# First version of a fused GroupNorm and linear-attention residual kernel: five hand-synchronised engine streams over 16 images, with split float32r matmuls

A Trainium2 kernel in raw Bass, reviewed for correctness before it was run.

## The reference

~~~python
import numpy as np
import jax
import jax.numpy as jnp
def _softmax(x, axis=-1):
    return jax.nn.softmax(x, axis=axis)
def _gelu(x):
    return jax.nn.gelu(x, approximate=True)
def _silu(x):
    return jax.nn.silu(x)
def _sigmoid(x):
    return jax.nn.sigmoid(x)
def _layernorm(x, axis=-1, eps=1e-5):
    m = jnp.mean(x, axis=axis, keepdims=True)
    v = jnp.var(x, axis=axis, keepdims=True)
    return (x - m) / jnp.sqrt(v + eps)
def _scatter_add(tgt, idx, src, axis=0):
    return tgt.at[idx].add(src)
def _segment_sum(src, seg, n):
    return jax.ops.segment_sum(src, seg, n)
kernel_name = 'mk_conv_preact_d1_conv_nchw512_98533f'
def setup_inputs(seed: int = 0):
    np.random.seed(seed)
    _w = jnp.asarray
    def _rec_inputs():
        import jax
        import jax.numpy as jnp
        _gk = jax.random.key(seed)
        x = -0.000125 + 0.9999 * jax.random.normal(jax.random.fold_in(_gk, 1), (16, 512, 64, 64), jnp.float32)
        return x
    x = _rec_inputs()
    def _L0_conv_setup():
        import jax, jax.numpy as jnp
        import numpy as np
        B, C, H, W = (16, 512, 64, 64)
        D = C // 8
        key = jax.random.key(seed)
        ks = jax.random.split(key, 8)
        s = 0.02
        x = jax.random.normal(ks[0], (B, C, H, W), dtype=jnp.float32)
        Wq = jax.random.normal(ks[1], (D, C), dtype=jnp.float32) * s
        bq = jnp.zeros((D,), dtype=jnp.float32)
        Wk = jax.random.normal(ks[2], (D, C), dtype=jnp.float32) * s
        bk = jnp.zeros((D,), dtype=jnp.float32)
        Wv = jax.random.normal(ks[3], (C, C), dtype=jnp.float32) * s
        bv = jnp.zeros((C,), dtype=jnp.float32)
        gamma = jnp.full((1,), 0.5, dtype=jnp.float32)
        return {'x': x, 'Wq': Wq, 'bq': bq, 'Wk': Wk, 'bk': bk, 'Wv': Wv, 'bv': bv, 'gamma': gamma}
    _L0_conv_all = _L0_conv_setup()
    _L0_conv_in = {k: v for k, v in _L0_conv_all.items() if k in ('Wq', 'bq', 'Wk', 'bk', 'Wv', 'bv', 'gamma', )}
    del _L0_conv_all
    return {
        "x": x,
        "L0_conv_Wq": _L0_conv_in["Wq"],
        "L0_conv_bq": _L0_conv_in["bq"],
        "L0_conv_Wk": _L0_conv_in["Wk"],
        "L0_conv_bk": _L0_conv_in["bk"],
        "L0_conv_Wv": _L0_conv_in["Wv"],
        "L0_conv_bv": _L0_conv_in["bv"],
        "L0_conv_gamma": _L0_conv_in["gamma"],
    }
def reference(x, L0_conv_Wq, L0_conv_bq, L0_conv_Wk, L0_conv_bk, L0_conv_Wv, L0_conv_bv, L0_conv_gamma):
    import jax
    import jax.numpy as jnp
    def _L0_conv_ref(x, Wq, bq, Wk, bk, Wv, bv, gamma):
        import jax, jax.numpy as jnp
        import numpy as np
        B, C, H, W = (16, 512, 64, 64)
        D = C // 8
        b, c, h, w = x.shape
        n = h * w
        xf = x.reshape(b, c, n)
        q = jnp.einsum('bcn,dc->bdn', xf, Wq) + bq[None, :, None]
        k = jnp.einsum('bcn,dc->bdn', xf, Wk) + bk[None, :, None]
        v = jnp.einsum('bcn,oc->bon', xf, Wv) + bv[None, :, None]
        vk = jnp.einsum('bcn,bdn->bcd', v, k)
        out = jnp.einsum('bcd,bdn->bcn', vk, q)
        out = out.reshape(b, c, h, w)
        return gamma * out + x
    def _gn(v, G=32, eps=1e-5):
        B_, C_, H_, W_ = v.shape
        g = v.reshape(B_, G, C_ // G, H_, W_)
        m = jnp.mean(g, axis=(2, 3, 4), keepdims=True)
        s = jnp.var(g, axis=(2, 3, 4), keepdims=True)
        return ((g - m) / jnp.sqrt(s + eps)).reshape(v.shape)
    def _ln_c(v, eps=1e-6):
        m = jnp.mean(v, axis=1, keepdims=True)
        s = jnp.var(v, axis=1, keepdims=True)
        return (v - m) / jnp.sqrt(s + eps)
    def _ln_t(v, eps=1e-5):
        m = jnp.mean(v, axis=-1, keepdims=True)
        s = jnp.var(v, axis=-1, keepdims=True)
        return (v - m) / jnp.sqrt(s + eps)
    def _to_tokens(v):
        B_, C_, H_, W_ = v.shape
        return v.reshape(B_, C_, H_ * W_).transpose(0, 2, 1)
    def _from_tokens(t, like):
        B_, C_, H_, W_ = like.shape
        return t.transpose(0, 2, 1).reshape(B_, C_, H_, W_)
    x = x + _L0_conv_ref(_gn(x), L0_conv_Wq, L0_conv_bq, L0_conv_Wk, L0_conv_bk, L0_conv_Wv, L0_conv_bv, L0_conv_gamma)
    return x
_drawn_inputs = setup_inputs
def setup_inputs(seed=0):
    import zlib
    import numpy as np
    out = dict(_drawn_inputs(seed))
    spreads = {'L0_conv_bq': (0.0, 0.1), 'L0_conv_bk': (0.0, 0.1), 'L0_conv_bv': (0.0, 0.1)}
    factors = {}
    for name, (base, spread) in spreads.items():
        noise = np.random.default_rng([zlib.crc32(name.encode()), seed]).standard_normal(out[name].shape)
        drawn = base * np.exp(spread * noise) if base else spread * noise
        out[name] = jnp.asarray(drawn.astype(out[name].dtype))
    for name, factor in factors.items():
        out[name] = (out[name] * factor).astype(out[name].dtype)
    return out
~~~

## The kernel

A first version; none has passed the check yet.

The kernel computes x + gn(x) + gamma·(vk·q) in one pass per image. It folds GroupNorm into the projection weights and rewrites vk as Wv·(Σ y kᵀ) plus a bias term, so v is never formed. The large products Σ x kᵀ and vk·q use float32r with high and low halves to keep fp32 accuracy. Two image buffers form a pipeline: while image p is projected and transposed, image p−1 is finished, stored and replaced by image p+1. Counted semaphores carry all ordering, and a two-bank PSUM ring carries the small matmuls and the output units.

~~~python
import concourse.bass as bass
from concourse import mybir
from contextlib import ExitStack
def bass_groupnorm_linear_attention(
    nc: bass.Bass,
    x: bass.AP,
    Wq: bass.AP,
    bq: bass.AP,
    Wk: bass.AP,
    bk: bass.AP,
    Wv: bass.AP,
    bv: bass.AP,
    gamma: bass.AP,
    out: bass.AP,
):
    f32, f32r = mybir.dt.float32, mybir.dt.float32r
    ALU = mybir.AluOpType
    ACT = mybir.ActivationFunctionType
    P = 128
    IMAGES, C, HEIGHT, WIDTH = x.shape
    N = HEIGHT * WIDTH
    D = Wq.shape[0]
    CC = C // P
    TN = 512
    TILES = N // TN
    CHUNKS = TN // P
    STEPS = TILES * CHUNKS
    GROUP = C // 32
    EPS = 1e-5
    LAG = CHUNKS
    assert 2 * D == P and CC == CHUNKS and IMAGES % 2 == 0
    STEP_SUM = LAG
    STEP_J = LAG + 1
    STEP_VK = LAG + 2
    STEP_OUT = LAG + 3
    UNITS = TILES * CC
    UNITS_AT = [0] * STEPS
    left = UNITS
    for s in range(STEP_OUT, STEPS):
        UNITS_AT[s] = min(2, left)
        left -= UNITS_AT[s]
    UNITS_BEFORE = [sum(UNITS_AT[:s]) for s in range(STEPS + 1)]
    STATS_AT = {min(STEPS - 1, STEP_OUT + 7 + (5 * t) // 2): [] for t in range(TILES)}
    for t in range(TILES):
        STATS_AT[min(STEPS - 1, STEP_OUT + 7 + (5 * t) // 2)].append(t)
    RING_STATS, RING_SMALL, RING_OUT = 4, 2, UNITS
    RING = RING_STATS + RING_SMALL + RING_OUT
    x_v = x.rearrange("b (c p) h w -> b p c (h w)", p=P)
    out_v = out.rearrange("b (c p) h w -> b p c (h w)", p=P)
    ctx = ExitStack()
    with ctx:
        def sb(name, shape, dt=f32):
            return ctx.enter_context(nc.sbuf_tensor(name, shape, dt))
        def pb(name, shape, dt=f32):
            return ctx.enter_context(nc.psum_tensor(name, shape, dt))
        def sem(name):
            return ctx.enter_context(nc.semaphore(name))
        X = [sb(f"X{i}", [P, CC, N]) for i in range(2)]
        q_hl = [sb(f"q_hl{i}", [P, N], f32r) for i in range(2)]
        xT_hi = sb("xT_hi", [P, CHUNKS, C], f32r)
        xT_lo = sb("xT_lo", [P, CHUNKS, C], f32r)
        kT_hl = [sb(f"kT_hl{i}", [P, CHUNKS, P], f32r) for i in range(2)]
        k_row = sb("k_row", [P, TN])
        k_nat = k_row[D:P, :]
        bv_row = k_row[0:1, 0:C]
        W_raw = sb("W_raw", [P, CC, P])
        W_fold = [sb(f"W_fold{i}", [P, CC, P]) for i in range(2)]
        WvT = sb("WvT", [P, CC, C])
        ST = sb("ST", [P, C])
        SC = ST[:, :].rearrange("p (c j) -> p c j", j=P)
        VK_hi = sb("VK_hi", [P, C], f32r)
        VK_lo = sb("VK_lo", [P, C], f32r)
        identity = sb("identity", [P, P])
        fold_halves = sb("fold_halves", [P, P])
        group_mean = sb("group_mean", [P, P])
        ones = sb("ones", [P, P])
        bn = sb("bn", [P, CC, TILES, 6])
        mv = sb("mv", [P, CC, 2])
        dev = sb("dev", [P, CC])
        e2 = sb("e2", [P, CC])
        gvar = sb("gvar", [P, CC])
        root = sb("root", [P, CC])
        r0 = sb("r0", [P, CC])
        r1 = sb("r1", [P, CC])
        beta_mean = sb("beta_mean", [P, CC, 2])
        b_raw = sb("b_raw", [P, 1])
        gamma_col = sb("gamma_col", [P, 1])
        kmean = sb("kmean", [P, 1])
        ksum_rows = sb("ksum_rows", [P, P])
        neg_mean = [sb(f"neg_mean{i}", [P, CC]) for i in range(2)]
        scale_a = [sb(f"scale_a{i}", [P, CC]) for i in range(2)]
        scale_a1 = [sb(f"scale_a1{i}", [P, CC]) for i in range(2)]
        beta = [sb(f"beta{i}", [P, CC]) for i in range(2)]
        b_fold = [sb(f"b_fold{i}", [P, 1]) for i in range(2)]
        ksum_all = [sb(f"ksum_all{i}", [P, P]) for i in range(2)]
        Wv_nat = X[1][:, 0, 0:CC * C].rearrange("p (o c) -> p o c", c=C)
        W_nat = X[1][:, 1, 0:C]
        ps_qk = [pb(f"ps_qk{i}", [P, TN]) for i in range(2)]
        ps_xT = [pb(f"ps_xT{i}", [P, C]) for i in range(2)]
        ps_kT = pb("ps_kT", [P, TN])
        ps_S = pb("ps_S", [P, C])
        ps_ring = [pb(f"ps_ring{i}", [P, TN]) for i in range(2)]
        s_weights = sem("s_weights")
        s_x = [[sem(f"s_x{i}_{t}") for t in range(TILES)] for i in range(2)]
        s_y = [sem(f"s_y{t}") for t in range(TILES)]
        s_const0 = sem("s_const0")
        s_const = sem("s_const")
        s_wt = sem("s_wt")
        s_wc = sem("s_wc")
        s_bn = sem("s_bn")
        s_stat = sem("s_stat")
        s_root = sem("s_root")
        s_fold = sem("s_fold")
        s_proj = sem("s_proj")
        s_xT = sem("s_xT")
        s_kT = sem("s_kT")
        s_S = sem("s_S")
        s_k = sem("s_k")
        s_qhi = sem("s_qhi")
        s_qlo = sem("s_qlo")
        s_kThi = sem("s_kThi")
        s_kTlo = sem("s_kTlo")
        s_xThi = sem("s_xThi")
        s_xTlo = sem("s_xTlo")
        s_sum = sem("s_sum")
        s_ring = sem("s_ring")
        s_free = sem("s_free")
        s_res = sem("s_res")
        block = ctx.enter_context(nc.Block())
        def tile_no(p, t):
            return p * TILES + t
        def step_no(p, s):
            return p * STEPS + s
        def is_int(v):
            return isinstance(v, int)
        def ring_stats(p, k):
            if is_int(p) and p == 0:
                return k
            return p * RING + (RING_STATS - RING) + k
        def ring_small(p, k):
            return ring_stats(p, (0 if is_int(p) and p == IMAGES else RING_STATS) + k)
        def ring_out(p, u):
            return ring_small(p, RING_SMALL + u)
        STAT = 11
        SMALL = 3
        def periods(eng, period):
            period(0, 0)
            with eng.Fori(0, IMAGES // 2 - 1) as it:
                period(it * 2 + 1, 1)
                period(it * 2 + 2, 0)
            period(IMAGES - 1, 1)
            period(IMAGES, 0)
        def wait_count(eng, s, value):
            if not is_int(value) or value > 0:
                eng.wait_ge(s, value)
        @block.sync
        def _(sp):
            sp.dma_start(W_nat[0:D, :], Wq).then_inc(s_weights, 16)
            sp.dma_start(W_nat[D:P, :], Wk).then_inc(s_weights, 16)
            sp.dma_start(Wv_nat, Wv.rearrange("(o p) c -> p o c", p=P)).then_inc(s_weights, 16)
            with nc.allow_non_contiguous_dma(reason="one bias per partition"):
                sp.dma_start(b_raw[0:D, :], bq.rearrange("(p a) -> p a", a=1)).then_inc(s_weights, 16)
                sp.dma_start(b_raw[D:P, :], bk.rearrange("(p a) -> p a", a=1)).then_inc(s_weights, 16)
                sp.dma_start(gamma_col[:, :], gamma.rearrange("(a n) -> a n", a=1).to_broadcast([P, 1]))\
                    .then_inc(s_weights, 16)
            sp.dma_start(bv_row, bv.rearrange("(a n) -> a n", a=1)).then_inc(s_weights, 16)
            def tile(buffer, t):
                return X[buffer][:, :, t * TN:(t + 1) * TN]
            def load(p, buffer, t):
                sp.dma_start(tile(buffer, t), x_v[p, :, :, t * TN:(t + 1) * TN])\
                    .then_inc(s_x[buffer][t], 16)
            for t in range(TILES):
                load(0, 0, t)
            sp.wait_ge(s_wc, CC + 1)
            for t in range(TILES):
                load(1, 1, t)
            def period(p, parity):
                if is_int(p) and p == 0:
                    return
                other = 1 - parity
                loads = not (is_int(p) and p >= IMAGES - 1)
                for t in range(TILES):
                    sp.wait_ge(s_free, ring_out(p, (t + 1) * CC))
                    sp.dma_start(out_v[p - 1, :, :, t * TN:(t + 1) * TN], tile(other, t)).then_inc(s_y[t], 16)
                    if loads and t >= 1:
                        sp.wait_ge(s_y[t - 1], p * 16)
                        load(p + 1, other, t - 1)
                if loads:
                    sp.wait_ge(s_y[TILES - 1], p * 16)
                    load(p + 1, other, TILES - 1)
            periods(sp, period)
            for t in range(TILES):
                sp.wait_ge(s_y[t], IMAGES * 16)
        @block.gpsimd
        def _(pool):
            nc.gpsimd.memset(identity[:, :], 0.0).then_inc(s_const0, 1)
            nc.gpsimd.memset(group_mean[:, :], 1.0 / GROUP).then_inc(s_const0, 1)
            nc.gpsimd.memset(ones[:, :], 1.0).then_inc(s_const0, 1)
            pool.wait_ge(s_const0, 3)
            nc.gpsimd.affine_select(out=identity[:, :], in_=identity[:, :], compare_op=ALU.not_equal, fill=1.0,
                                    base=0, pattern=[[-1, P]], channel_multiplier=1).then_inc(s_const, 1)
            gm = group_mean[:, :].rearrange("p (g c) -> p g c", c=GROUP)
            nc.gpsimd.affine_select(out=gm, in_=gm, compare_op=ALU.is_ge, fill=0.0, base=0,
                                    pattern=[[-GROUP, P // GROUP], [0, GROUP]], channel_multiplier=1)\
                .then_inc(s_const0, 1)
            pool.wait_ge(s_const0, 4)
            nc.gpsimd.affine_select(out=gm, in_=gm, compare_op=ALU.is_ge, fill=0.0, base=GROUP - 1,
                                    pattern=[[GROUP, P // GROUP], [0, GROUP]], channel_multiplier=-1)\
                .then_inc(s_const, 1)
            def period(p, parity):
                if is_int(p) and p == IMAGES:
                    return
                if is_int(p) and p == 0:
                    pool.wait_ge(s_wc, 1)
                pool.wait_ge(s_stat, p * STAT + 9)
                for c in range(CC):
                    nc.gpsimd.tensor_scalar(W_fold[parity][:, c, :], W_raw[:, c, :], scale_a[parity][:, c:c + 1],
                                            1.0, ALU.mult, ALU.mult).then_inc(s_fold, 1)
                pool.wait_ge(s_stat, p * STAT + 10)
                for t in range(TILES):
                    pool.wait_ge(s_proj, tile_no(p, t) + 1)
                    pool.wait_ge(s_xT, step_no(p, (t + 1) * CHUNKS))
                    for c in range(CC):
                        xs = X[parity][:, c, t * TN:(t + 1) * TN]
                        nc.gpsimd.tensor_scalar(xs, xs, scale_a1[parity][:, c:c + 1], beta[parity][:, c:c + 1],
                                                ALU.mult, ALU.add).then_inc(s_res, 1)
            periods(pool, period)
        @block.scalar
        def _(act):
            def tile_out(p, parity, t):
                n = tile_no(p, t)
                bank = ps_qk[t % 2]
                if t == 0:
                    act.wait_ge(s_stat, p * STAT + 11)
                act.wait_ge(s_proj, n + 1)
                wait_count(act, s_kT, n)
                nc.scalar.activation(k_nat, bank[D:P, :], ACT.Identity, bias=b_fold[parity][D:P, :]).then_inc(s_k, 1)
                nc.scalar.activation(q_hl[parity][0:D, t * TN:(t + 1) * TN], bank[0:D, :], ACT.Identity,
                                     bias=b_fold[parity][0:D, :]).then_inc(s_qhi, 1)
            def kT_high(p, t):
                n = tile_no(p, t)
                act.wait_ge(s_kT, n + 1)
                wait_count(act, s_S, (n - 1) * CHUNKS)
                nc.scalar.activation(kT_hl[t % 2][:, :, 0:D], ps_kT[:, 0:CHUNKS * D].rearrange("p (j d) -> p j d", d=D),
                                     ACT.Copy).then_inc(s_kThi, 1)
            def xT_high(p, s):
                g = step_no(p, s)
                act.wait_ge(s_xT, g + 1)
                wait_count(act, s_S, g - LAG + 1)
                nc.scalar.activation(xT_hi[:, s % CHUNKS, :], ps_xT[s % 2][:, :], ACT.Copy).then_inc(s_xThi, 1)
            def period(p, parity):
                tail = is_int(p) and p == IMAGES
                first = is_int(p) and p == 0
                for s in range(LAG if tail else STEPS):
                    t, j = s // CHUNKS, s % CHUNKS
                    if j == 0 and not (first and s == 0):
                        tp, tt, par = (p, t - 1, parity) if t else (p - 1, TILES - 1, 1 - parity)
                        tile_out(tp, par, tt)
                        kT_high(tp, tt)
                    if s == 0 and not tail:
                        act.wait_ge(s_free, ring_stats(p, 1) + 1)
                        nc.scalar.activation(root[:, :], gvar[:, :], ACT.Sqrt).then_inc(s_root, 1)
                    if not tail:
                        xT_high(p, s)
            periods(act, period)
        @block.tensor
        def _(pe):
            def ring(number, k, parts):
                wait_count(pe, s_free, number - 1)
                bank = ps_ring[k % 2]
                for columns, lhsT, rhs, start, stop in parts:
                    last = nc.tensor.matmul(bank[:, columns], lhsT, rhs, start=start, stop=stop)
                last.then_inc(s_ring, 1)
            pe.wait_ge(s_const, 2)
            pe.wait_ge(s_weights, 16 * 7)
            for c in range(CC):
                last = nc.tensor.transpose(ps_xT[0][:, c * P:(c + 1) * P], W_nat[:, c * P:(c + 1) * P],
                                           identity[:, :])
            last.then_inc(s_wt, 1)
            for c in range(CC):
                wait_count(pe, s_wc, c)
                for o in range(CC):
                    last = nc.tensor.transpose(ps_xT[(c + 1) % 2][:, o * P:(o + 1) * P],
                                               Wv_nat[:, o, c * P:(c + 1) * P], identity[:, :])
                last.then_inc(s_wt, 1)
            pe.wait_ge(s_wc, CC + 1)
            def project(p, parity, t, c):
                if c == 0:
                    n = tile_no(p, t)
                    wait_count(pe, s_k, n - 1)
                    wait_count(pe, s_qlo, n - 1)
                if t == 0:
                    pe.wait_ge(s_fold, p * CC + c + 1)
                mm = nc.tensor.matmul(ps_qk[t % 2][:, :], W_fold[parity][:, c, :],
                                      X[parity][:, c, t * TN:(t + 1) * TN], start=(c == 0), stop=(c == CC - 1))
                if c == CC - 1:
                    mm.then_inc(s_proj, 1)
            def transpose_x(p, parity, s):
                g = step_no(p, s)
                wait_count(pe, s_xTlo, g - 1)
                for c in range(CC):
                    last = nc.tensor.transpose(ps_xT[s % 2][:, c * P:(c + 1) * P],
                                               X[parity][:, c, s * P:(s + 1) * P], identity[:, :])
                last.then_inc(s_xT, 1)
            def transpose_k(p, t):
                n = tile_no(p, t)
                pe.wait_ge(s_k, n + 1)
                wait_count(pe, s_kTlo, n)
                for j in range(CHUNKS):
                    last = nc.tensor.transpose(ps_kT[:, j * D:(j + 1) * D], k_nat[:, j * P:(j + 1) * P],
                                               identity[D:P, D:P])
                last.then_inc(s_kT, 1)
            def x_kT(p, s):
                t, j = s // CHUNKS, s % CHUNKS
                if j == 0:
                    pe.wait_ge(s_kTlo, tile_no(p, t) + 1)
                if s == 0:
                    wait_count(pe, s_sum, (p - 1) * SMALL + 1)
                pe.wait_ge(s_xTlo, step_no(p, s) + 1)
                nc.tensor.matmul(ps_S[:, :], kT_hl[t % 2][:, j, :], xT_hi[:, j, :], start=(s == 0), stop=False)
                nc.tensor.matmul(ps_S[:, :], kT_hl[t % 2][:, j, :], xT_lo[:, j, :], start=False,
                                 stop=(s == STEPS - 1)).then_inc(s_S, 1)
            def output_unit(p, other, u):
                t, c = u // CC, u % CC
                if u == 0:
                    pe.wait_ge(s_free, ring_out(p, 0))
                    pe.wait_ge(s_qlo, p * TILES)
                q = q_hl[other][:, t * TN:(t + 1) * TN]
                everything = slice(0, TN)
                ring(ring_out(p, u), u, [(everything, VK_hi[:, c * P:(c + 1) * P], q, True, False),
                                      (everything, VK_lo[:, c * P:(c + 1) * P], q, False, True)])
            def period(p, parity):
                tail = is_int(p) and p == IMAGES
                first = is_int(p) and p == 0
                other = 1 - parity
                for s in range(STEPS):
                    t, j = s // CHUNKS, s % CHUNKS
                    if not tail:
                        if s == 0:
                            pe.wait_ge(s_stat, p * STAT + 1)
                            ring(ring_stats(p, 0), 0, [(slice(0, CC), group_mean[:, :], mv[:, :, 0], True, True)])
                        if s == 2:
                            project(p, parity, 0, 0)
                            project(p, parity, 0, 1)
                        if s >= 2:
                            project(p, parity, t, j)
                    if j == 0 and not (first and s == 0) and s < (LAG if tail else STEPS):
                        transpose_k(*((p, t - 1) if t else (p - 1, TILES - 1)))
                    if not tail:
                        transpose_x(p, parity, s)
                        if s == 0:
                            pe.wait_ge(s_stat, p * STAT + 4)
                            ring(ring_stats(p, 1), 1, [(slice(0, CC), group_mean[:, :], e2[:, :], True, True)])
                    if s == STEP_J and not first:
                        pe.wait_ge(s_sum, (p - 1) * SMALL + 1)
                        ring(ring_small(p, 0), 0, [(slice(c * P, (c + 1) * P), ST[:, c * P:(c + 1) * P],
                                                 fold_halves[:, :], True, True) for c in range(CC)])
                    if s == STEP_VK and not first:
                        pe.wait_ge(s_sum, (p - 1) * SMALL + 2)
                        ring(ring_small(p, 1), 1,
                             [(slice(0, C), SC[:, c, :], WvT[:, c, :], c == 0, False) for c in range(CC)]
                             + [(slice(0, C), ksum_all[other][0:1, :], bv_row, False, True)])
                    if not first:
                        for u in range(UNITS_BEFORE[s], UNITS_BEFORE[s + 1]):
                            output_unit(p, other, u)
                    if s < LAG and not first:
                        x_kT(p - 1, STEPS - LAG + s)
                    elif s >= LAG and not tail:
                        x_kT(p, s - LAG)
                    if not tail and s == 1:
                        pe.wait_ge(s_stat, p * STAT + 10)
                        ring(ring_stats(p, 2), 2, [(slice(0, 2), W_raw[:, c, :], beta_mean[:, c, :], c == 0, c == CC - 1)
                                                for c in range(CC)])
                        pe.wait_ge(s_stat, p * STAT + 11)
                        ring(ring_stats(p, 3), 3, [(slice(0, P), ones[D:P, :], ksum_rows[D:P, :], True, True)])
            periods(pe, period)
        @block.vector
        def _(dve):
            dve.wait_ge(s_const, 2)
            for h in range(2):
                nc.vector.tensor_tensor(fold_halves[:, h * D:(h + 1) * D], identity[:, 0:D], identity[:, D:P],
                                        ALU.add)
            dve.wait_ge(s_wt, 1)
            nc.vector.tensor_copy(W_raw[:, :, :].rearrange("p c j -> p (c j)"), ps_xT[0][:, :]).then_inc(s_wc, 1)
            for c in range(CC):
                dve.wait_ge(s_wt, c + 2)
                nc.vector.tensor_copy(WvT[:, c, :], ps_xT[(c + 1) % 2][:, :]).then_inc(s_wc, 1)
            def tile_stats(p, buffer, t):
                dve.wait_ge(s_x[buffer][t], (p - buffer + 2) * 8)
                for c in range(CC):
                    nc.vector.bn_stats(bn[:, c, t, :], X[buffer][:, c, t * TN:(t + 1) * TN]).then_inc(s_bn, 1)
            def taken(number, k):
                dve.wait_ge(s_ring, number + 1)
                return ps_ring[k % 2]
            def chain(ins, value):
                ins.then_inc(s_stat, 1)
                dve.wait_ge(s_stat, value)
            def means(p):
                dve.wait_ge(s_bn, (p + 1) * TILES * CC)
                for c in range(CC):
                    last = nc.vector.bn_aggr(mv[:, c, :], bn[:, c, :, :].rearrange("p t k -> p (t k)"))
                chain(last, p * STAT + 1)
            def variances(p, parity):
                bank = taken(ring_stats(p, 0), 0)
                nc.vector.tensor_scalar(neg_mean[parity][:, :], bank[:, 0:CC], -1.0, None, ALU.mult)\
                    .then_inc(s_free, 1)
                dve.wait_ge(s_free, ring_stats(p, 0) + 1)
                chain(nc.vector.tensor_tensor(dev[:, :], mv[:, :, 0], neg_mean[parity][:, :], ALU.add),
                      p * STAT + 2)
                chain(nc.vector.tensor_tensor(r0[:, :], dev[:, :], dev[:, :], ALU.mult), p * STAT + 3)
                nc.vector.tensor_tensor(e2[:, :], r0[:, :], mv[:, :, 1], ALU.add).then_inc(s_stat, 1)
            def scales(p, parity):
                bank = taken(ring_stats(p, 1), 1)
                nc.vector.tensor_scalar(gvar[:, :], bank[:, 0:CC], EPS, None, ALU.add).then_inc(s_free, 1)
                dve.wait_ge(s_root, p + 1)
                a, a1 = scale_a[parity][:, :], scale_a1[parity][:, :]
                chain(nc.vector.reciprocal(r0[:, :], root[:, :]), p * STAT + 5)
                chain(nc.vector.tensor_tensor(r1[:, :], r0[:, :], r0[:, :], ALU.mult), p * STAT + 6)
                chain(nc.vector.tensor_tensor(r1[:, :], r1[:, :], gvar[:, :], ALU.mult), p * STAT + 7)
                chain(nc.vector.tensor_scalar(r1[:, :], r1[:, :], -0.5, 1.5, ALU.mult, ALU.add), p * STAT + 8)
                chain(nc.vector.tensor_tensor(a, r0[:, :], r1[:, :], ALU.mult), p * STAT + 9)
                nc.vector.tensor_tensor(beta[parity][:, :], a, neg_mean[parity][:, :], ALU.mult)
                nc.vector.tensor_tensor(beta_mean[:, :, 0], a, neg_mean[parity][:, :], ALU.mult)
                nc.vector.tensor_tensor(beta_mean[:, :, 1], a, dev[:, :], ALU.mult)
                nc.vector.tensor_scalar(a1, a, 1.0, None, ALU.add).then_inc(s_stat, 1)
            def biases(p, parity):
                bank = taken(ring_stats(p, 2), 2)
                nc.vector.tensor_tensor(b_fold[parity][:, :], bank[:, 0:1], b_raw[:, :], ALU.add)
                nc.vector.tensor_tensor(kmean[:, :], bank[:, 1:2], b_raw[:, :], ALU.add).then_inc(s_free, 1)
                dve.wait_ge(s_free, ring_stats(p, 2) + 1)
                nc.vector.tensor_scalar(ksum_rows[:, :], fold_halves[:, :], kmean[:, :], float(N), ALU.mult,
                                        ALU.mult).then_inc(s_stat, 1)
                bank = taken(ring_stats(p, 3), 3)
                nc.vector.tensor_copy(ksum_all[parity][:, :], bank[:, 0:P]).then_inc(s_free, 1)
            def q_low(p, parity, t):
                q = slice(t * TN, (t + 1) * TN)
                dve.wait_ge(s_qhi, tile_no(p, t) + 1)
                nc.vector.scalar_tensor_tensor(out=q_hl[parity][D:P, q], in0=ps_qk[t % 2][0:D, :],
                                               scalar=b_fold[parity][0:D, :],
                                               in1=q_hl[parity][0:D, q].bitcast(f32),
                                               op0=ALU.add, op1=ALU.subtract).then_inc(s_qlo, 1)
            def kT_low(p, t):
                dve.wait_ge(s_kThi, tile_no(p, t) + 1)
                nc.vector.tensor_tensor(kT_hl[t % 2][:, :, D:P],
                                        ps_kT[:, 0:CHUNKS * D].rearrange("p (j d) -> p j d", d=D),
                                        kT_hl[t % 2][:, :, 0:D].bitcast(f32), ALU.subtract).then_inc(s_kTlo, 1)
            def xT_low(p, s):
                j = s % CHUNKS
                dve.wait_ge(s_xThi, step_no(p, s) + 1)
                nc.vector.tensor_tensor(xT_lo[:, j, :], ps_xT[s % 2][:, :], xT_hi[:, j, :].bitcast(f32),
                                        ALU.subtract).then_inc(s_xTlo, 1)
            def gather_sum(p):
                dve.wait_ge(s_S, p * STEPS)
                nc.vector.tensor_copy(ST[:, :], ps_S[:, :]).then_inc(s_sum, 1)
            def normalise_sum(p, other):
                bank = taken(ring_small(p, 0), 0)
                for c in range(CC):
                    last = nc.vector.scalar_tensor_tensor(out=SC[:, c, :], in0=ksum_all[other][:, :],
                                                          scalar=neg_mean[other][:, c:c + 1],
                                                          in1=bank[:, c * P:(c + 1) * P],
                                                          op0=ALU.mult, op1=ALU.add)
                last.then_inc(s_free, 1)
                dve.wait_ge(s_free, ring_small(p, 0) + 1)
                for c in range(CC):
                    last = nc.vector.tensor_scalar(SC[:, c, :], SC[:, c, :], scale_a[other][:, c:c + 1], None,
                                                   ALU.mult)
                last.then_inc(s_sum, 1)
            def split_vk(p):
                bank = taken(ring_small(p, 1), 1)
                nc.vector.tensor_scalar(VK_hi[:, :], bank[:, :], gamma_col[:, :], None, ALU.mult)\
                    .then_inc(s_sum, 1)
                dve.wait_ge(s_sum, p * SMALL)
                nc.vector.scalar_tensor_tensor(out=VK_lo[:, :], in0=bank[:, :], scalar=gamma_col[:, :],
                                               in1=VK_hi[:, :].bitcast(f32), op0=ALU.mult, op1=ALU.subtract)\
                    .then_inc(s_free, 1)
            def result(p, other, u):
                t, c = u // CC, u % CC
                bank = taken(ring_out(p, u), u)
                dve.wait_ge(s_res, ((p - 1) * TILES + t) * CC + c + 1)
                y = X[other][:, c, t * TN:(t + 1) * TN]
                nc.vector.tensor_tensor(y, bank[:, :], y, ALU.add).then_inc(s_free, 1)
            def period(p, parity):
                tail = is_int(p) and p == IMAGES
                first = is_int(p) and p == 0
                last = is_int(p) and p == IMAGES - 1
                other = 1 - parity
                for s in range(STEPS):
                    t, j = s // CHUNKS, s % CHUNKS
                    if s == 0:
                        if not tail:
                            means(p)
                        if not first:
                            q_low(p - 1, other, TILES - 1)
                        if not tail:
                            variances(p, parity)
                        if not first:
                            kT_low(p - 1, TILES - 1)
                        if not tail:
                            scales(p, parity)
                    elif j == 0 and not tail:
                        q_low(p, parity, t - 1)
                        kT_low(p, t - 1)
                    if not first:
                        if s == STEP_SUM:
                            gather_sum(p)
                        if s == STEP_J:
                            normalise_sum(p, other)
                        if s == STEP_VK:
                            split_vk(p)
                        for u in range(UNITS_BEFORE[s], UNITS_BEFORE[s + 1]):
                            result(p, other, u)
                    if not tail:
                        xT_low(p, s)
                        if s == 1:
                            biases(p, parity)
                        if not last:
                            for tt in STATS_AT.get(s, []):
                                tile_stats(p + 1, other, tt)
            dve.wait_ge(s_weights, 16 * 7)
            for t in range(TILES):
                tile_stats(0, 0, t)
            periods(dve, period)
_INS = ['x', 'L0_conv_Wq', 'L0_conv_bq', 'L0_conv_Wk', 'L0_conv_bk', 'L0_conv_Wv', 'L0_conv_bv', 'L0_conv_gamma']
def kernel(**inputs):
    import numpy as _np
    import concourse.bacc as _bacc
    from concourse import mybir as _mybir
    from concourse.bass_utils import run_bass_kernel_spmd as _run
    nc = _bacc.Bacc("TRN2", target_bir_lowering=False, num_devices=1)
    arrays, args = {}, []
    for name in _INS:
        a = _np.ascontiguousarray(inputs[name])
        arrays[f"in_{name}_dram"] = a
        args.append(nc.dram_tensor(f"in_{name}_dram", a.shape, _mybir.dt.from_np(a.dtype), kind="ExternalInput").ap())
    shape, dtype = inputs['x'].shape, _mybir.dt.from_np(_np.dtype('float32'))
    args.append(nc.dram_tensor("out_0_dram", shape, dtype, kind="ExternalOutput").ap())
    bass_groupnorm_linear_attention(nc, *args)
    r = _run(nc, [arrays], core_ids=[0])
    return r.results[0]["out_0_dram"]
~~~

## The check

The check is the build for the chip, then a run in the instruction-level simulator with its race detector on. The run must end, and the outputs must be finite and agree with the reference within bounds. The ways it can end:

A. it passes
B. a data race: two accesses to the same memory (SBUF, PSUM or DRAM) that nothing orders, a PSUM bank conflict among them
C. a semaphore race: a wait that different increments can meet, or an increment or clear that is not ordered with a wait and can change what the wait sees
D. deadlock or hang: instructions wait on each other for ever, whether the build finds the cycle, the simulator stops, or the run times out
E. NaN or inf turns up in an output or on the way
F. wrong values: finite, but they differ from the reference by more than the check allows
G. a read of memory that was never written or still holds another tile's data, or an access out of bounds
H. the build refuses the kernel: no space, an operand or instruction that the hardware rules do not allow, or a check of the builder such as low-precision accumulation
I. the chip stops the program with an error

## The review, before the run

**Space.** The large SBUF tensors, constants and `bn` come to 209,664 B per partition. `ksum_rows`, `ksum_all` and the small columns bring this to about 211.5–211.9 KB, against about 212,800 B (about 208 KiB) usable. It is tight but fits. PSUM is 2+2+1+1+2 = 8 banks, one per tensor.

**Ring.** Image 0 takes numbers 0–3. For p≥1 the stats start at (p−1)·38+4, small at +4 and outputs at +6. The tail has no stats, and `ring_small` accounts for that. All group sizes are even, so number parity equals `k % 2`. `wait_count(pe, s_free, number - 1)` therefore means the last user of the same bank was freed. DVE alone increments `s_free`, in PE's order.

**`s_stat`.** The increments per image are means 1, variances 2–4, scales 5–10 and `ksum_rows` 11, which matches `STAT = 11`. Dependent DVE operations wait on their own or a later DVE completion. Examples are `chain`, `s_free` before `ksum_rows` and `s_sum` before `VK_lo`.

**`ps_qk`.** `project` waits for `s_k` and `s_qlo` ≥ n−1, so tile n−2 has been drained. DVE reads the bank only after `s_qhi`, which follows both ACT reads.

**`ps_xT`, `xT_hi`, `xT_lo`.** PE waits `s_xTlo` ≥ g−1. ACT waits `s_S` ≥ g−3, so the slot's use at step g−4 is over. DVE inherits that through `s_xThi`.

**`ps_kT`, `kT_hl`.** PE waits `s_kTlo` ≥ n. ACT waits `s_S` ≥ (n−1)·4, which retires tile n−2.

**`ps_S`, `ST`.** The first accumulation of image p waits for `(p - 1) * SMALL + 1`. `gather_sum` waits for `p * STEPS`. `SC` overwrites `ST` only after `taken(ring_small(p, 0), 0)`.

**`q_hl`, `VK`.** Output unit 0 waits for `s_free` ≥ `ring_out(p, 0)` and `s_qlo` ≥ 8p. ACT's rewrite one period later waits on `s_proj`, which follows all output matmuls in PE order.

**X buffers.** Pool rescales tile t only after `s_proj` and `s_xT`. DVE adds after `s_res`. The store waits for `ring_out(p, (t + 1) * CC)`, and the reload waits for `s_y` ≥ 16p. The stats wait `(p - buffer + 2) * 8` gives 16, 32, … for each buffer. Weights staged in `X[1]` are protected by `s_wc` ≥ 5. Periods 15 and 16 may both have a store outstanding on one `s_y`, but only the full total of 256 is waited for.

**Deadlock.** At step 0, DVE runs means, `q_low`, variances, `kT_low`, scales. PE runs ring 0, `transpose_k`, `transpose_x`, ring 1, `x_kT`. ACT runs `tile_out`, `kT_high`, Sqrt, `xT_high`. Each wait is met by work earlier in another stream. At step 4, `gather_sum` needs only PE steps 0–3, and `x_kT(p,0)` follows it. Tile t is stored after DVE step 8+2t. Its reload follows the store of t+1, about step 10+2t, and its stats start at min(31, 14+⌊2.5t⌋). The final tile is stored after step 22 and needed at 31.

**Loop.** Seven trips cover p=1..14. Periods 0, 15 and 16 are peeled, and the greatest loaded index is 15.

**Mathematics.** Group variance is the mean of (var + dev²). `ksum` is N·(Wk·a·dev + bk). All four hi/lo products are included. The residual is (1+a)x + beta, which matches the reference.

**Initialisation and operands.** Every read column is written: `ps_kT` 256 of 256, both `q_hl` halves, and `b_raw` on 128 rows. No DVE operation takes two PSUM inputs. `q_low` writes partitions 64–127 from inputs at 0–63, but its SBUF inputs share a start quadrant. The PSUM page's `first_mm` rule holds, because no two open accumulation groups share a bank.

The place deserving least trust is build acceptance: roughly 1 KB of SBUF slack, register expressions in waits and DRAM indices, float32r outputs and the partition-shifted `q_low`. After that come DVE writes without their own increment (`beta`, `b_fold`, `fold_halves`), which rely on in-order completion.

Chances: A 62%, B 8%, C 3%, D 5%, E 1%, F 7%, G 2%, H 11%, I 1%.

Forecast: A

## The result

The version passed the check.

## Why

The check passed as a whole. No earlier try and no run with a part left out is shown, so what follows is what the code orders. Every slip named below is not run.

**PSUM ring numbers.** PE allows itself a bank with `wait_count(pe, s_free, number - 1)`, which means the last user of that bank was freed. Image 0 uses numbers 0–3, image 1 starts at 4, and period 15 covers 536–573. The tail starts at 574 because `ring_small` uses 0 instead of `RING_STATS` when `p == IMAGES`. Without that case the tail's first number would be 578. PE would wait for 577 frees when 574 exist, and would hang.

**Period start.** In PE code, ring 0 waits for `s_stat` from `means` and stands before `transpose_k` of the previous image's last tile. In DVE code, `means(p)` stands before `kT_low(p - 1, TILES - 1)`. If `kT_low` came first, DVE would wait for `s_kThi`. ACT's `kT_high` would wait for `s_kT`, and PE would be held at ring 0 waiting for `means`, a cycle.

**Projection banks.** Tile n reuses the bank of tile n−2. `project` waits for `s_k` and `s_qlo` ≥ n−1, so the ACT and DVE reads of n−2 are finished. DVE's own read follows `s_qhi`, which ACT raises after both of its reads. Waits of n−2 would not by themselves cover those reads, though by then PE has also passed waits in `transpose_k` on `s_k` and in `x_kT` on `s_kTlo` that cover tile n−2.

**Transposed x.** Slot `s % CHUNKS` was last used at step g−4. ACT waits for `s_S` ≥ `g - LAG + 1`, which is g−3, so both matmuls of step g−4 are done. DVE writes `xT_lo` only after `s_xThi`. One count lower would race with those matmuls.

**Running sum.** PE restarts `ps_S` only after `wait_count(pe, s_sum, (p - 1) * SMALL + 1)`, which follows `gather_sum`. `SC` shares memory with `ST`, and `normalise_sum` overwrites it only after `taken(ring_small(p, 0), 0)`, when PE has read `ST`.

**Image buffers.** Pool rescales a tile after both `s_proj` and `s_xT` cover it. DVE adds after `s_res`, the store waits for `ring_out(p, (t + 1) * CC)`, and the reload waits for `s_y` ≥ `p * 16`. Each tile of each buffer has its own load semaphore. The Trainium skill's page "DMA: Bandwidth & Descriptors" explains why two loads in flight on one semaphore could satisfy a wait early.

**Values.** `kT_hl` stacks high and low halves of k, so `ps_S` holds both row sets and `fold_halves` adds them. That fold also repeats the result in both column halves of `SC`, which become the two row halves of VK and let one matmul meet both halves of `q_hl`. With hi and lo of x and VK, all four products of each float32r product are kept. The factors `-0.5, 1.5` refine the reciprocal square root.

**Space.** The SBUF tensors sum to 211,508 B per partition, or about 211,872 B if each is rounded to 32 B, against roughly 212,992 B. One more 2 KiB tensor, such as a separate `bv_row`, would exceed that.

**Not settled.** The pass does not show how near the outputs came to the bound, whether every wait is needed, or how much each split product contributes.

## On a chip

A simulator pass leaves open the accuracy of the float32r matmuls and rounded halves on silicon, on which nothing shown gives a figure. The Trainium skill's page "ScalarE: Activation LUTs" reports inexact `Sqrt` results; the code refines the reciprocal afterwards, but no chip run is shown.

## The review in hindsight

The forecast of A was right. The deciding work was counting: ring numbers 0–3, then (p−1)·38+4, with the tail handled separately, and the store, reload and statistics of each tile placed on one step scale (8+2t, about 10+2t, min(31, 14+⌊2.5t⌋)). Those counts bear on hangs and overwrites in the ring and the image buffers.

One step is thinner than the rest. For step 0 the review lists three streams and says "Each wait is met by work earlier in another stream" without walking the waits. The claim holds, but the order that matters, `means` before `kT_low` because PE's ring 0 precedes `transpose_k`, is not drawn out.

Build acceptance was named as the least trusted place. The build accepted the register expressions, the float32r outputs and the partition-shifted `q_low`. The review had already noted that the SBUF inputs of `q_low` share a start quadrant and that no DVE operation takes two PSUM inputs.

## What to carry to other kernels

When loop trips are peeled from a hand-synchronised kernel, compute the last number of each trip and the first of the next, the peeled tail included, because a base shifted up can turn into a wait nobody can meet, and one shifted down into a wait met too early. For each reused buffer, name its previous user's step and check that a wait, direct or through another stream, covers that user's completion count. Where several streams start a period together, write out each stream's order and check that no producer stands behind a wait that needs its own result.
